# A change to a kernel

A Trainium2 kernel in raw Bass. Each change is traced through the code before it is run; then its result is given, and at the end why.

## The inputs

The reference program's inputs, by name, type and shape:

~~~text
x: float32 [32, 32, 512]
condB_coeff: float32 [32]
itok_B_0_15: int32 [32]
mask_Bx4096x4096_ik1: int32 [32, 512, 512]
L0_cond_W: float32 [512, 512]
L0_cond_b: float32 [512]
L1_cond_weights: float32 [16, 32, 32]
~~~

## The kernel

This version passes the check below.

~~~python
from contextlib import ExitStack
import concourse.bass as bass
from concourse import mybir
F32 = mybir.dt.float32
I32 = mybir.dt.int32
ALU = mybir.AluOpType
ACT = mybir.ActivationFunctionType
AX_X = mybir.AxisListType.X
P = 128
def cond_resid_kernel(
    nc: bass.Bass,
    x: bass.AP,
    coeff: bass.AP,
    cond: bass.AP,
    mask: bass.AP,
    W: bass.AP,
    bias: bass.AP,
    weights: bass.AP,
    out: bass.AP,
):
    B, S, D = x.shape
    NCOND, C, _ = weights.shape
    T = D // P
    BG = P // S
    G = B // BG
    SLOTS = 2 * BG
    LAST = G - 1
    PIECES = [(0, 2), (2, 3), (3, 4)]
    GAP = P // NCOND
    assert S == C == 32 and T == BG == 4 and G % 2 == 0 and B * S == 2 * T * P and 2 * NCOND == C
    x_v = x.rearrange("b s d -> (b s) d").rearrange("(n p r) d -> n p (r d)", n=2, r=T)
    out_v = out.rearrange("(g b) s d -> g (b s) d", b=BG)
    mask_v = mask.rearrange("b (p t) o -> b p (t o)", p=P)
    w_v = W.rearrange("(p q) i -> p q i", q=T)
    cw_v = weights.rearrange("n c d -> n (c d)")
    with ExitStack() as ctx:
        def sb(name, shape, dt=F32):
            return ctx.enter_context(nc.sbuf_tensor(name, shape, dt))
        def pb(name, shape):
            return ctx.enter_context(nc.psum_tensor(name, shape, F32))
        def sem(name):
            return ctx.enter_context(nc.semaphore(name))
        raw = sb("raw", [P, SLOTS, T * D], I32)
        sgn = sb("sgn", [P, SLOTS, T * D])
        x_in = sgn[:, SLOTS - 2:SLOTS, :]
        xT = sb("xT", [P, T, B * S])
        x1 = sb("x1", [P, SLOTS, D])
        w_in = x1[:, 0:T, :]
        cw = x1[:, T:T + C * C // D, :].rearrange("n a e -> n (a e)")
        y = sb("y", [P, G, D])
        ones_w = y[:, 0:T, :]
        wT = sb("wT", [P, T, D])
        w2 = sb("w2", [P, B, C])
        x_now = sb("x_now", [P, 2, T, P])
        w2_now = sb("w2_now", [P, 2, BG * C])
        ident = sb("ident", [P, P])
        lane = sb("lane", [P, 1])
        kq = sb("kq", [P, 1])
        ones = sb("ones", [C, P])
        row = sb("row", [1, 2 * B])
        cond_row = sb("cond_row", [1, B], I32)
        wrap = sb("wrap", [1, B])
        bias_row = sb("bias_row", [1, D])
        bias_all = sb("bias_all", [P, D])
        factors = sb("factors", [P, 2, B])
        coeffs = sb("coeffs", [P, 2, B])
        twice_c = coeffs[:, 0, :]
        minus_c = coeffs[:, 1, :]
        onehot = sb("onehot", [P, T, B])
        acc = pb("acc", [P, BG, D])
        mix = pb("mix", [P, 2, D])
        gat = pb("gat", [P, 2, D])
        mask_landed = [sem(f"mask_landed{n}") for n in range(SLOTS)]
        piece_landed = [sem(f"piece_landed{n}") for n in range(len(PIECES))]
        w_landed = sem("w_landed")
        x_landed = [sem(f"x_landed{n}") for n in range(2)]
        small_landed = sem("small_landed")
        cw_zero = sem("cw_zero")
        cw_landed = sem("cw_landed")
        cw_ready = sem("cw_ready")
        lane_ready = sem("lane_ready")
        ident_zero = sem("ident_zero")
        ones_w_zero = sem("ones_w_zero")
        ones_w_ready = sem("ones_w_ready")
        table_step = sem("table_step")
        row_ready = sem("row_ready")
        bc_done = sem("bc_done")
        bias_done = sem("bias_done")
        bias_ready = sem("bias_ready")
        coeff_ready = sem("coeff_ready")
        onehot_ready = sem("onehot_ready")
        gather_done = sem("gather_done")
        w2_turned = sem("w2_turned")
        wT_done = sem("wT_done")
        wT_ready = sem("wT_ready")
        xtr_done = sem("xtr_done")
        xT_act = sem("xT_act")
        staged = sem("staged")
        signs = sem("signs")
        acc_done = sem("acc_done")
        x1_ready = sem("x1_ready")
        mix_done = sem("mix_done")
        y_ready = sem("y_ready")
        stored = sem("stored")
        block = ctx.enter_context(nc.Block())
        @block.sync
        def _(sp):
            sp.dma_start(w_in, w_v).then_inc(w_landed, 16)
            for n in range(2):
                sp.dma_start(x_in[:, n, :], x_v[n, :, :]).then_inc(x_landed[n], 16)
            sp.dma_start(raw[:, 0:2, :], mask_v[0:2, :, :].rearrange("b p e -> p b e")).then_inc(mask_landed[0], 16)
            for b in range(2, B - 1):
                if b >= SLOTS:
                    sp.wait_ge(acc_done, b - SLOTS + 1)
                sp.dma_start(raw[:, b % SLOTS, :], mask_v[b, :, :]).then_inc(mask_landed[b % SLOTS], 16)
            sp.wait_ge(acc_done, B - SLOTS)
            for n, (t0, t1) in enumerate(PIECES):
                lo, hi = D * t0, D * t1
                sp.dma_start(raw[:, SLOTS - 1, lo:hi], mask_v[B - 1, :, lo:hi]).then_inc(piece_landed[n], 16)
            for g in range(LAST):
                sp.wait_ge(y_ready, g + 1)
                sp.dma_start(out_v[g, :, :], y[:, g, :]).then_inc(stored, 16)
            sp.wait_ge(y_ready, G)
            sp.dma_start(out_v[LAST, 0:P - S, :], y[0:P - S, LAST, :]).then_inc(stored, 16)
            sp.wait_ge(y_ready, G + 1)
            sp.dma_start(out_v[LAST, P - S:P, :], y[P - S:P, LAST, :]).then_inc(stored, 16)
            sp.wait_ge(stored, 16 * G + 16)
        @block.gpsimd
        def _(pool):
            nc.gpsimd.iota(lane[:, :], [[0, 1]], base=0, channel_multiplier=1,
                           allow_small_or_imprecise_dtypes=True).then_inc(lane_ready, 1)
            pool.wait_ge(lane_ready, 1)
            nc.gpsimd.tensor_scalar(kq[:, :], lane[:, :], 1.0 / GAP, None, ALU.mult)
            nc.gpsimd.memset(ones[:, :], 1.0)
            nc.gpsimd.memset(ident[:, :], 0.0).then_inc(ident_zero, 1)
            pool.wait_ge(ident_zero, 1)
            nc.gpsimd.affine_select(out=ident[:, :], in_=ident[:, :], compare_op=ALU.not_equal, fill=1.0,
                                    base=0, pattern=[[-1, P]], channel_multiplier=1)
            for n, factor in enumerate([2.0, -1.0]):
                nc.gpsimd.memset(factors[:, n, :], factor)
            nc.gpsimd.memset(ones_w, 0.0).then_inc(ones_w_zero, 1)
            pool.wait_ge(ones_w_zero, 1)
            nc.gpsimd.affine_select(out=ones_w, in_=ones_w, compare_op=ALU.not_equal, fill=1.0,
                                    base=0, pattern=[[1, T], [-1, D]], channel_multiplier=T)\
                .then_inc(ones_w_ready, 1)
            nc.gpsimd.memset(cw, 0.0).then_inc(cw_zero, 1)
            pool.wait_ge(cw_landed, 16)
            nc.gpsimd.tensor_scalar(cw[:, 0:C * C:C + 1], cw[:, 0:C * C:C + 1], 1.0, None, ALU.add)\
                .then_inc(cw_ready, 1)
            for g in range(G):
                if g == 0:
                    pool.wait_ge(xT_act, 2)
                elif g == G // 2:
                    pool.wait_ge(xT_act, 4)
                if g >= 2:
                    pool.wait_ge(y_ready, g - 1)
                nc.gpsimd.tensor_copy(x_now[:, g % 2, :, :], xT[:, :, P * g:P * g + P]).then_inc(staged, BG // 2)
                if g == 0:
                    pool.wait_ge(w2_turned, 1)
                nc.gpsimd.tensor_copy(w2_now[:, g % 2, :].rearrange("p (b d) -> p b d", b=BG),
                                      w2[:, BG * g:BG * g + BG, :]).then_inc(staged, BG // 2)
        @block.scalar
        def _(act):
            act.dma_start(cond_row[:, :], cond.unsqueeze(0)).then_inc(small_landed, 16)
            act.dma_start(row[:, B:2 * B], coeff.unsqueeze(0)).then_inc(small_landed, 16)
            act.dma_start(bias_row[:, :], bias.unsqueeze(0)).then_inc(small_landed, 16)
            act.wait_ge(cw_zero, 1)
            act.dma_start(cw[0:P:GAP, :], cw_v).then_inc(cw_landed, 16)
            def copy_x(n, t, banks):
                act.wait_ge(xtr_done, T * n + t + 2)
                nc.scalar.activation(xT[:, t:t + 2, D * n:D * n + D], banks, ACT.Copy).then_inc(xT_act, 1)
            copy_x(0, 0, mix[:, :, :])
            copy_x(0, 2, gat[:, :, :])
            copy_x(1, 0, acc[:, 0:2, :])
            copy_x(1, 2, acc[:, 2:T, :])
            act.wait_ge(bias_done, 1)
            nc.scalar.activation(bias_all[:, :], gat[:, 0, :], ACT.Copy).then_inc(bias_ready, 1)
            def evacuate(b):
                act.wait_ge(acc_done, b + 1)
                return nc.scalar.activation(x1[:, b % SLOTS, :], acc[:, b % BG, :], ACT.Copy)
            for b in range(B - 3):
                evacuate(b).then_inc(x1_ready, 1)
            evacuate(B - 3)
            act.wait_ge(piece_landed[1], 16)
            nc.scalar.activation(sgn[:, SLOTS - 1, 2 * D:3 * D], raw[:, SLOTS - 1, 2 * D:3 * D], ACT.Identity,
                                 bias=minus_c[:, B - 1:B], scale=twice_c[:, B - 1:B]).then_inc(x1_ready, 1)
            evacuate(B - 2).then_inc(x1_ready, 1)
            act.wait_ge(acc_done, B)
            for lo, done, count in [(0, x1_ready, 1), (D // 2, staged, BG // 2)]:
                nc.scalar.activation(x1[:, SLOTS - 1, lo:lo + D // 2], acc[:, BG - 1, lo:lo + D // 2], ACT.Copy)\
                    .then_inc(done, count)
        @block.vector
        def _(dve):
            dve.wait_ge(small_landed, 48)
            nc.vector.tensor_scalar(wrap[:, :], cond_row[:, :], 0.0, float(NCOND), ALU.is_lt, ALU.mult)\
                .then_inc(table_step, 1)
            dve.wait_ge(table_step, 1)
            nc.vector.scalar_tensor_tensor(row[:, 0:B], cond_row[:, :], float(-NCOND), wrap[:, :],
                                           ALU.max, ALU.add).then_inc(row_ready, 1)
            dve.wait_ge(bc_done, 1)
            nc.vector.tensor_scalar(onehot[:, :, :], gat[:, 1, 0:B].unsqueeze(1).to_broadcast([P, T, B]),
                                    float(NCOND - 1), kq[:, 0:1], ALU.min, ALU.is_equal).then_inc(onehot_ready, 1)
            nc.vector.tensor_tensor(coeffs[:, :, :], gat[:, 1, B:2 * B].unsqueeze(1).to_broadcast([P, 2, B]),
                                    factors[:, :, :], ALU.mult).then_inc(coeff_ready, 1)
            for t, ready, count in [(0, wT_done, T), (2, coeff_ready, 1)]:
                dve.wait_ge(ready, count)
                nc.vector.tensor_tensor(wT[:, t:t + 2, :], acc[:, t:t + 2, :],
                                        ones_w[:, t:t + 2, :], ALU.add)\
                    .then_inc(wT_ready, 1)
            def convert(b, t0, t1):
                lo, hi = D * t0, D * t1
                return nc.vector.tensor_scalar(sgn[:, b % SLOTS, lo:hi], raw[:, b % SLOTS, lo:hi],
                                               twice_c[:, b:b + 1], minus_c[:, b:b + 1], ALU.mult, ALU.add)
            def finish(g, p0, p1):
                nc.vector.scalar_tensor_tensor(y[p0:p1, g, :], bias_all[p0:p1, :], gat[p0:p1, g % 2, 0:1],
                                               mix[p0:p1, g % 2, :], ALU.mult, ALU.add).then_inc(y_ready, 1)
            for b in range(B - 1):
                if b != 1:
                    dve.wait_ge(mask_landed[b % SLOTS], 16 * (b // SLOTS) + (0 if b % SLOTS == 1 else 16))
                convert(b, 0, T).then_inc(signs, 1)
                if b == 2:
                    dve.wait_ge(gather_done, 1)
                    nc.vector.transpose(w2[:, :, :].rearrange("p b d -> p d b"),
                                        mix[:, :, :].rearrange("p n (d c) -> p (n d) c", c=C)).then_inc(w2_turned, 1)
                if b % BG == 0 and b > 0:
                    dve.wait_ge(mix_done, 2 * (b // BG))
                    finish(b // BG - 1, 0, P)
            dve.wait_ge(piece_landed[0], 16)
            convert(B - 1, 0, 2)
            dve.wait_ge(piece_landed[2], 16)
            convert(B - 1, 3, T).then_inc(signs, 1)
            dve.wait_ge(mix_done, 2 * G - 1)
            finish(LAST, 0, P - S)
            dve.wait_ge(mix_done, 2 * G)
            finish(LAST, P - S, P)
        @block.tensor
        def _(pe):
            pe.wait_ge(ones_w_ready, 1)
            pe.wait_ge(w_landed, 16)
            for t in range(T):
                for q in range(T):
                    last = nc.tensor.transpose(acc[:, t, :].rearrange("p (a q) -> p q a", q=T)[:, q, :],
                                               w_in[:, q, :].rearrange("p (a t) -> p t a", t=T)[:, t, :],
                                               ident[:, :])
                last.then_inc(wT_done, 1)
            pe.wait_ge(row_ready, 1)
            nc.tensor.matmul(gat[:, 1, 0:2 * B], ones[0:1, :], row[:, :], start=True, stop=True).then_inc(bc_done, 1)
            def transpose_x(n, t, bank):
                for r in range(T):
                    last = nc.tensor.transpose(bank.rearrange("p (i r) -> p r i", r=T)[:, r, :],
                                               x_in[:, n, D * r:D * r + D].rearrange("p (a t) -> p t a", t=T)[:, t, :],
                                               ident[:, :])
                last.then_inc(xtr_done, 1)
            pe.wait_ge(x_landed[0], 16)
            transpose_x(0, 0, mix[:, 0, :])
            transpose_x(0, 1, mix[:, 1, :])
            transpose_x(0, 2, gat[:, 0, :])
            pe.wait_ge(onehot_ready, 1)
            pe.wait_ge(coeff_ready, 1)
            transpose_x(0, 3, gat[:, 1, :])
            pe.wait_ge(x_landed[1], 16)
            pe.wait_ge(wT_ready, 2)
            for t in range(T):
                transpose_x(1, t, acc[:, t, :])
            pe.wait_ge(xT_act, 2)
            nc.tensor.matmul(gat[:, 0, :], ones[0:1, :], bias_row[:, :], start=True, stop=True).then_inc(bias_done, 1)
            pe.wait_ge(cw_ready, 1)
            for n in range(2):
                last = nc.tensor.matmul(
                    mix[:, n, :], onehot[:, :, :].rearrange("n t b -> n (t b)"),
                    cw.rearrange("n (c d) -> n d c", c=C)[:, n * NCOND:n * NCOND + NCOND, :],
                    start=True, stop=True)
            last.then_inc(gather_done, 1)
            def linear(g, j):
                for t in range(T):
                    nc.tensor.matmul(acc[S * t:S * t + S, j, :], x_now[:, g, t, S * j:S * j + S], wT[:, t, :],
                                     start=True, stop=False)
            def signed(g, j):
                for t in range(T):
                    last = nc.tensor.matmul(acc[S * t:S * t + S, j, :], x_now[:, g, t, S * j:S * j + S],
                                            sgn[:, BG * g + j, D * t:D * t + D], start=False, stop=True)
                last.then_inc(acc_done, 1)
            def second(g, j, lo, hi):
                return nc.tensor.matmul(mix[S * j:S * j + S, g, lo:hi], w2_now[:, g, C * j:C * j + C],
                                        x1[:, BG * g + j, lo:hi], start=True, stop=True)
            pe.wait_ge(xT_act, 4)
            pe.wait_ge(bias_ready, 1)
            with nc.Fori(0, B, SLOTS, engines=bass.OrderedEngineSet([pe.engine]), hint_back_edge=True) as turn:
                for g in range(2):
                    first = BG * g
                    pe.wait_ge(staged, turn + (first + BG // 2))
                    for j in range(2):
                        linear(g, j)
                        pe.wait_ge(signs, turn + (first + j + 1))
                        signed(g, j)
                    pe.wait_ge(staged, turn + (first + BG))
                    nc.tensor.matmul(gat[:, g, 0:1], w2_now[0:C, g, :], ones[0:C, 0:1], start=True, stop=True)
                    for j in range(2, BG):
                        linear(g, j)
                    pe.wait_ge(signs, turn + (first + BG - 1))
                    signed(g, BG - 2)
                    pe.wait_ge(x1_ready, turn + (first + 2))
                    pe.wait_ge(signs, turn + (first + BG))
                    signed(g, BG - 1)
                    pe.wait_ge(x1_ready, turn + (first + BG - 1))
                    for j in range(BG - 1):
                        last = second(g, j, 0, D)
                    last.then_inc(mix_done, 1)
                    pe.wait_ge(x1_ready, turn + (first + BG))
                    second(g, BG - 1, 0, D // 2)
                    pe.wait_ge(staged, turn + (first + BG + BG // 2))
                    second(g, BG - 1, D // 2, D).then_inc(mix_done, 1)
_INS = ["x", "condB_coeff", "itok_B_0_15", "mask_Bx4096x4096_ik1", "L0_cond_W", "L0_cond_b", "L1_cond_weights"]
def kernel(**inputs):
    import numpy as _np
    import concourse.bacc as _bacc
    from concourse import mybir as _mybir
    from concourse.bass_utils import run_bass_kernel_spmd as _run
    nc = _bacc.Bacc("TRN2", target_bir_lowering=False, num_devices=1)
    arrays, args = {}, []
    for name in _INS:
        a = _np.ascontiguousarray(inputs[name])
        arrays[f"in_{name}_dram"] = a
        args.append(nc.dram_tensor(f"in_{name}_dram", a.shape, _mybir.dt.from_np(a.dtype), kind="ExternalInput").ap())
    out = nc.dram_tensor("out_dram", inputs["x"].shape, _mybir.dt.float32, kind="ExternalOutput").ap()
    cond_resid_kernel(nc, *args, out)
    r = _run(nc, [arrays], core_ids=[0])
    return r.results[0]["out_dram"]
~~~

## The check

Each version is built for the chip and then run in the instruction-level simulator with its race detector on. The run must end, and the outputs must be finite and agree with the reference within bounds. A version can fail by a data race, a semaphore race, a deadlock, NaN or inf, wrong values, a read of memory that it has not written, or a refusal by the build. The simulator fills memory that was never written with NaN and refuses most reads of bytes that still belong to an earlier tile.

## Change 1, to the kernel above

~~~diff
--- before.py
+++ after.py
@@ -102,6 +102,7 @@
         mix_done = sem("mix_done")
         y_ready = sem("y_ready")
         stored = sem("stored")
+        last_stored = sem("last_stored")
         block = ctx.enter_context(nc.Block())
         @block.sync
         def _(sp):
@@ -123,8 +124,9 @@
             sp.wait_ge(y_ready, G)
             sp.dma_start(out_v[LAST, 0:P - S, :], y[0:P - S, LAST, :]).then_inc(stored, 16)
             sp.wait_ge(y_ready, G + 1)
-            sp.dma_start(out_v[LAST, P - S:P, :], y[P - S:P, LAST, :]).then_inc(stored, 16)
-            sp.wait_ge(stored, 16 * G + 16)
+            sp.dma_start(out_v[LAST, P - S:P, :], y[P - S:P, LAST, :]).then_inc(last_stored, 16)
+            sp.wait_ge(stored, 16 * G)
+            sp.wait_ge(last_stored, 16)
         @block.gpsimd
         def _(pool):
             nc.gpsimd.iota(lane[:, :], [[0, 1]], base=0, channel_multiplier=1,
@@ -233,6 +235,7 @@
             finish(LAST, 0, P - S)
             dve.wait_ge(mix_done, 2 * G)
             finish(LAST, P - S, P)
+            dve.wait_ge(stored, 16 * G)
         @block.tensor
         def _(pe):
             pe.wait_ge(ones_w_ready, 1)
~~~

### Trace

1. The diff, hunk by hunk.
   - Hunk 1 creates one more semaphore, `last_stored`.
   - Hunk 2 (sync): the DMA of `y[P - S:P, LAST, :]` to `out_v[LAST, P - S:P, :]` now increments `last_stored` instead of `stored`. The final wait `stored >= 16 * G + 16` becomes `stored >= 16 * G` plus `last_stored >= 16`.
   - Hunk 3 (vector): after `finish(LAST, P - S, P)`, `dve.wait_ge(stored, 16 * G)` is added.
   - No buffer, PSUM bank, shape or index changes.

2. Constants. `T == 4` and P = 128 give D = 512. S = 32 and `B * S == 2 * T * P` = 1024 give B = 32. BG = 4, G = 8, LAST = 7, SLOTS = 8.

3. Semaphore budget. The lists hold 8 + 3 + 2 = 13 semaphores. The single ones before the change are `w_landed`, `small_landed`, three `cw_*`, `lane_ready`, `ident_zero`, two `ones_w_*`, `table_step`, `row_ready`, `bc_done`, two `bias_*`, `coeff_ready`, `onehot_ready`, `gather_done`, `w2_turned`, two `wT_*`, `xtr_done`, `xT_act`, `staged`, `signs`, `acc_done`, `x1_ready`, `mix_done`, `y_ready` and `stored`: 29. With `last_stored` the total is 43. The Trainium skill's overview gives 256 per NeuronCore, so space is no problem.

4. Is the total of `stored` still what the waits ask? `for g in range(LAST)` issues g = 0..6, which is 7 DMAs and 112. The DMA of `out_v[LAST, 0:P - S, :]` adds 16, making 128. The wait value is 16 * 8 = 128, the exact total. The old total was 144 with a wait of 144, so 16 left with the moved increment and 16 left the wait.

5. Could 128 be met by a different mix of increments? Several stores are in flight on `stored` together, and the Trainium skill's DMA page warns that a shared semaphore can pass an intermediate threshold through a later DMA's early engine completions. Here the only threshold ever waited for is 128, and all eight DMAs together supply exactly 128. Every increment must have arrived, so no alternative mix exists. The ninth DMA, which could have polluted the count had it stayed on `stored`, now goes to `last_stored`; that is what makes 128 unambiguous for the new vector wait.

6. `last_stored`: one DMA increments it by 16, and the one wait asks for 16. Its increment is a multiple of 16, as a DMA needs, and no earlier use disturbs it.

7. Does the vector wait close a cycle? At that point vector has issued everything. Its `y_ready` increments are seven from the loop (b = 4, 8, ..., 28 give `finish(0)` to `finish(6)`), one from `finish(LAST, 0, P - S)` making 8, and one from `finish(LAST, P - S, P)` making 9. SP needs `y_ready >= 1..7` for the seven stores and `>= 8` for the eighth. All of these come from instructions ahead of the new wait, so `stored` reaches 128 without anything behind that wait.

8. Does some engine need vector past the new wait? It is the last line of the vector body. Tensor's last needs are `signs >= 32` and `x1_ready`/`staged` values; `signs` reaches 32 at `convert(B - 1, 3, T)`, earlier in the body. Pool needs `y_ready >= 6` at g = 7. SP needs `y_ready >= 9`, incremented by `finish(LAST, P - S, P)`, issued before the wait. A wait blocks later dispatch on its sequencer and leaves that issued instruction to complete. Had the wait stood before the last `finish`, it would only delay, since 128 does not need `y_ready` 9.

9. Memory around the last stores. The eighth store reads `y[0:96, 7, :]`, while the last `finish` writes `y[96:128, 7, :]`: disjoint partitions. The ninth reads `y[96:128, 7, :]` after `y_ready >= 9`. Since 9 is the full total of `y_ready`, both `finish` writes are complete. The DRAM halves are disjoint as well, rows 0..95 and 96..127 of `out_v[7]`.

10. Does the run still end with all output landed? SP waits for 128 on `stored`, covering eight stores, and for 16 on `last_stored`, covering the ninth. All nine are covered, and the order of the two waits is immaterial because both only look upward and nothing clears either semaphore in the body.

11. Two engines now wait on `stored`, SP and vector. A `wait_ge` consumes nothing, as `staged` and `y_ready` with waiters on several engines already require. The vector wait carries no operand and needs no memory legality.

12. Weighing: the riskiest new access is the vector wait at 128 on a semaphore shared by eight DMAs. It closes because `stored` now totals exactly 128, its suppliers depend only on `y_ready` up to 8, and `.then_inc(last_stored, 16)` keeps the ninth store out. No fault is found; the forecast is a pass.

Verdict before the run: it passes the check (chance of passing: 96 in 100).

### Result

The version passed the check. It also gave the right result on a Trainium2 chip.

## Why change 1 passed

A near version failed with a semaphore race:

~~~text
SemaphoreRace: DVE (I-551) waits for semaphore $141 stored >= 128, which can be met by SP (I-113) (incremented it to 16), SP (I-115) (incremented it to 32), SP (I-117) (incremented it to 48), SP (I-119) (incremented it to 64), SP (I-121) (incremented it to 80), SP (I-123) (incremented it to 96), SP (I-125) (incremented it to 112), SP (I-127) (incremented it to 128) and also by SP (I-115) (incremented it to 32), SP (I-117) (incremented it to 48), SP (I-119) (incremented it to 64), SP (I-121) (incremented it to 80), SP (I-123) (incremented it to 96), SP (I-125) (incremented it to 112), SP (I-127) (incremented it to 128), SP (I-129) (incremented it to 144): on hardware the wait may pass after e [cut]
~~~

From that version to this one:

~~~diff
--- before.py
+++ after.py
@@ -103,4 +103,5 @@
         y_ready = sem("y_ready")
         stored = sem("stored")
+        last_stored = sem("last_stored")
         block = ctx.enter_context(nc.Block())
         @block.sync
@@ -124,6 +125,7 @@
             sp.dma_start(out_v[LAST, 0:P - S, :], y[0:P - S, LAST, :]).then_inc(stored, 16)
             sp.wait_ge(y_ready, G + 1)
-            sp.dma_start(out_v[LAST, P - S:P, :], y[P - S:P, LAST, :]).then_inc(stored, 16)
-            sp.wait_ge(stored, 16 * G + 16)
+            sp.dma_start(out_v[LAST, P - S:P, :], y[P - S:P, LAST, :]).then_inc(last_stored, 16)
+            sp.wait_ge(stored, 16 * G)
+            sp.wait_ge(last_stored, 16)
         @block.gpsimd
         def _(pool):
~~~

The riskiest place is `dve.wait_ge(stored, 16 * G)`, which asks for 128. In the near version all nine output stores incremented `stored`, 144 in total, so 128 was an intermediate value. The message lists two sets of eight increments that meet the DVE wait. One is SP I-113 to I-127. The other leaves out I-113 and takes in I-129, which increments to 144.

I-129 is likely the `y[P - S:P, LAST, :]` store. It waits only for `y_ready` at G + 1, not for an earlier store, so its completion may stand in for one of theirs. The Trainium skill's DMA page gives the reason: completion is not FIFO per issuing engine, and two DMAs in flight on one semaphore can fill each other's count.

Here that store has `.then_inc(last_stored, 16)`. `stored` then totals 7 * 16 + 16 = 128, so the DVE wait and SP's `sp.wait_ge(stored, 16 * G)` both need every increment. `last_stored` has one producer of 16 and one wait for 16. The rule that decides is the message's: a wait must not be one that different increments can meet.

No deadlock follows, because the eight suppliers need `y_ready` only up to 8 and both `finish(LAST, ...)` calls stand before the new wait.

The trace in hindsight. The forecast was right. Step 5 decided it: 128 is the exact total of `stored`, and the ninth store "now goes to `last_stored`". That is the near version's fault, seen from the passing side.

Step 11 is false where it says "as `staged` and `y_ready` with waiters on several engines": `staged` is waited for by the tensor engine alone, while pool and scalar only increment it. `y_ready` does have two waiters, SP and pool. The finding does not rest on this.

The recounts hold: 43 semaphores, 128 on `stored`, 9 on `y_ready`, 32 on `signs`. The result settles the open doubts about the end of the run and about two engines waiting on `stored`; the chip run also gave the right result.

To carry over. When a wait is added on a semaphore shared by several DMAs in flight, compare its value with the total of all increments that may have been issued by then: below that total, a later DMA whose increment is ordered neither after the wait nor after the increments it counts can stand in for an earlier one, and moving the later DMA to its own semaphore makes the value exact.
